# Two conditioned transformer layers with self-attention, cross-attention, rotary embedding and MLP

A Trainium2 kernel in raw Bass, and a series of changes to it. Each change is traced through the code, then its result is given.

`make_plan` lays out one list of steps for eight attention units and four MLP units on two streams, and `merged` interleaves the score cells of one unit with the front of the next and the ending of the one before. In each of `ITER` trips the engines walk this same list, GpSimd only its normalization steps: TensorE does products and transposes, VectorE normalization, maxima and residual sums, ScalarE exponentials and copies, GpSimd the reciprocal square roots. The residual `x` stays in SBUF and is updated in place by each `yT` step. Products pass through the two `ps_misc` banks, numbered by `st.use`, and through dedicated PSUM buffers for maxima, scores and attention output. Counting semaphores order the steps, and those of the loop are cleared after each trip.

## The inputs

The reference program's inputs, by name, type and shape:

~~~text
x: float32 [16, 128, 128]
cond_1024: float32 [16, 128]
ctx_1024: float32 [16, 120, 128]
L0_xcond_W_mod: float32 [128, 768]
L0_xcond_b_mod: float32 [768]
L0_xcond_W_qkv: float32 [128, 384]
L0_xcond_b_qkv: float32 [384]
L0_xcond_W_proj: float32 [128, 128]
L0_xcond_b_proj: float32 [128]
L0_xcond_W_qc: float32 [128, 128]
L0_xcond_b_qc: float32 [128]
L0_xcond_W_kvc: float32 [128, 256]
L0_xcond_b_kvc: float32 [256]
L0_xcond_W_cproj: float32 [128, 128]
L0_xcond_b_cproj: float32 [128]
L0_xcond_W_mlp1: float32 [128, 512]
L0_xcond_b_mlp1: float32 [512]
L0_xcond_W_mlp2: float32 [512, 128]
L0_xcond_b_mlp2: float32 [128]
L1_xcond_ln1_w: float32 [256, 128]
L1_xcond_ln1_b: float32 [256]
L1_xcond_ln2_w: float32 [256, 128]
L1_xcond_ln2_b: float32 [256]
L1_xcond_ln3_w: float32 [256, 128]
L1_xcond_ln3_b: float32 [256]
L1_xcond_qkv_w: float32 [384, 128]
L1_xcond_sa_out_w: float32 [128, 128]
L1_xcond_q_w: float32 [128, 128]
L1_xcond_k_w: float32 [128, 128]
L1_xcond_v_w: float32 [128, 128]
L1_xcond_ca_out_w: float32 [128, 128]
L1_xcond_ffn_w1: float32 [512, 128]
L1_xcond_ffn_b1: float32 [512]
L1_xcond_ffn_w2: float32 [128, 512]
L1_xcond_ffn_b2: float32 [128]
~~~

## The kernel

This version passes the check below.

~~~python
from contextlib import ExitStack
import numpy as np
import concourse.bass as bass
from concourse import mybir
ALU = mybir.AluOpType
ACT = mybir.ActivationFunctionType
AX_X = mybir.AxisListType.X
F32 = mybir.dt.float32
F32R = mybir.dt.float32r
P = 128
D = 128
B = 16
NS_CTX = 120
H = 16
HD = D // H
SCALE = HD ** -0.5
CB = 4
CT = CB * P
STREAMS = 2
ITER = B // (CB * STREAMS)
HG = 4
NG = H // HG
GH = H // 2
FF = 4
VW = HD + 1
WCOLS = {}
def _pack_names():
    names = [("mod", 6 * D), ("ln", 6 * D), ("condT", B),
             ("q0", D), ("k0", D), ("v0", D), ("o0", D),
             ("q1", D), ("k1", D), ("v1", D), ("o1", D), ("w1_0", FF * D), ("w2_0", FF * D),
             ("q2", D), ("q2s", D), ("k2", D), ("k2s", D), ("v2", D), ("o2", D),
             ("q3", D), ("q3s", D), ("k3", D), ("k3s", D), ("v3", D), ("o3", D),
             ("w1_1", FF * D), ("w2_1", FF * D)]
    at = 0
    for n, w in names:
        WCOLS[n] = (at, w)
        at += w
    return at
W_TOTAL = _pack_names()
W_FIRST = WCOLS["q0"][0]
W_SECOND = WCOLS["w1_0"][0]
BIAS = {n: i for i, n in enumerate(
    ["mod0", "mod1", "mod2", "mod3", "mod4", "mod5", "ln0", "ln1", "ln2", "ln3", "ln4", "ln5",
     "q0", "k0", "v0", "o0", "q1", "k1", "v1", "o1",
     "b1_0_0", "b1_0_1", "b1_0_2", "b1_0_3", "b2_0", "b1_1_0", "b1_1_1", "b1_1_2", "b1_1_3", "b2_1"])}
NB = len(BIAS)
CONST = {"ident": (0, P), "headmask": (P, H), "qmask": (P + H, 2 * GH),
         "cos": (P + H + 2 * GH, P), "sin": (P + H + 2 * GH + P, P)}
NCONST = P + H + 2 * GH + 2 * P
SHIFT_A, MULT_A, GATE_A, SHIFT_M, MULT_M, GATE_M, MULT_1, SHIFT_1, MULT_2, SHIFT_2, MULT_3, SHIFT_3 = range(12)
NV = 12
ATTN = [
    dict(eps=1e-6, mult=MULT_A, shift=SHIFT_A, cross=False, rope=False, gate=GATE_A, bias=True),
    dict(eps=1e-6, mult=None, shift=None, cross=True, rope=False, gate=None, bias=True),
    dict(eps=1e-5, mult=MULT_1, shift=SHIFT_1, cross=False, rope=True, gate=None, bias=False),
    dict(eps=1e-5, mult=MULT_2, shift=SHIFT_2, cross=True, rope=True, gate=None, bias=False),
]
MLP = [
    dict(eps=1e-6, mult=MULT_M, shift=SHIFT_M, gate=GATE_M, act="tanh"),
    dict(eps=1e-5, mult=MULT_3, shift=SHIFT_3, gate=None, act="erf"),
]
class Step:
    def __init__(self, kind, **at):
        self.kind = kind
        self.__dict__.update(at)
def make_plan():
    def front(f):
        a, s = f // STREAMS, f % STREAMS
        at = dict(f=f, a=a, s=s)
        head = [Step("ln", spec=ATTN[a], **at), Step("xT", spec=ATTN[a], **at)]
        if a == 1:
            head = [Step("cln", **at), Step("cT", **at)] + head
        head += [Step("k", **at), Step("q", **at), Step("v", **at)]
        tail = []
        for n in range(NG):
            tail.append(Step("kmask", n=n, **at))
            for b in range(CB):
                tail.append(Step("max", n=n, b=b, **at))
            if n % 2:
                tail.append(Step("mT", g=n // 2, **at))
                tail.append(Step("qmask", g=n // 2, **at))
        return head, tail
    def back(f):
        a, s = f // STREAMS, f % STREAMS
        at = dict(f=f, a=a, s=s)
        steps = []
        cells = [(b, n) for b in range(CB) for n in range(NG)]
        for i, (b, n) in enumerate(cells):
            steps.append([Step("score", b=b, n=n, i=i, **at)])
            if i >= 1:
                pb, pn = cells[i - 1]
                steps[-1].append(Step("value", b=pb, n=pn, i=i - 1, **at))
                if pn == NG - 1:
                    steps[-1].append(Step("copy", b=pb, **at))
                if pn == 0 and pb >= 1:
                    steps[-1].append(Step("norm", b=pb - 1, **at))
        end = [Step("value", b=CB - 1, n=NG - 1, i=len(cells) - 1, **at), Step("copy", b=CB - 1, **at),
               Step("norm", b=CB - 1, **at),
               Step("aT", **at), Step("o", **at), Step("yT", **at)]
        return steps, end
    def mlp(m):
        layer, s = m // STREAMS, m % STREAMS
        at = dict(m=m, a=layer, s=s)
        steps = [Step("ln", spec=MLP[layer], **at), Step("xT", spec=MLP[layer], **at)]
        steps += [Step("h", j=j, **at) for j in range(FF)]
        steps += [Step("h2", **at), Step("yT", **at)]
        if layer == 1:
            steps.append(Step("store", **at))
        return steps
    def merged(cells, ending, others):
        out = []
        cells = [c for c in cells]
        slots = len(cells)
        for i, cell in enumerate(cells):
            out += cell
            if ending:
                out += {0: ending[0:2], 1: ending[2:4], 2: ending[4:5], 3: ending[5:6]}.get(i, [])
            first = 3
            done = max(i - first + 1, 0)
            out += others[len(others) * max(done - 1, 0) // (slots - first):len(others) * done // (slots - first)]
        return out
    units = len(ATTN) * STREAMS
    plan, ending = [], []
    plan.append(Step("load"))
    h, t = front(0)
    plan += h + t
    for f in range(units):
        cells, end = back(f)
        nf = f + 1
        if nf < units:
            h, t = front(nf)
            others = h + t
            if nf // STREAMS == 2:
                others = mlp(nf % STREAMS) + others
        else:
            others = mlp(STREAMS)
        plan += merged(cells, ending, others)
        ending = end
    plan += ending + mlp(STREAMS + 1)
    seen = {}
    for st in plan:
        st.k = seen.get(st.kind, 0)
        seen[st.kind] = st.k + 1
    uses, turned = [], 0
    for st in plan:
        st.use = len(uses)
        if st.kind == "xT":
            uses.append(("xnT_ready", CB * (st.k + 1)))
        elif st.kind == "cT":
            uses.append(("cnT_ready", st.k + 1))
        elif st.kind == "q":
            uses += ([("rope_read", 4 * rope_no(st.f) + 3), ("rope_read", 4 * rope_no(st.f) + 4)]
                     if ATTN[st.a]["rope"] else [("q_ready", 3 * (st.f + 1))])
        elif st.kind == "k":
            uses += ([("rope_read", 4 * rope_no(st.f) + 1), ("rope_read", 4 * rope_no(st.f) + 2)]
                     if ATTN[st.a]["rope"] else [("k_ready", 2 * (st.f + 1))])
        elif st.kind == "v":
            uses.append(("v_ready", st.k + 1))
        elif st.kind == "mT":
            uses.append(("maxT_ready", st.k + 1))
        elif st.kind == "aT":
            uses.append(("attT_ready", st.k + 1))
        elif st.kind == "h":
            uses.append(("hT_ready", st.k + 1))
        elif st.kind in ("o", "h2"):
            turned += 1
            uses.append(("y_ready", turned))
        elif st.kind == "yT":
            uses.append(("x_ready", st.k + 1))
    return plan, uses
def rope_no(f):
    return sum(ATTN[g // STREAMS]["rope"] for g in range(f))
def block_kernel(nc, weights, biases, consts, x_in, ctx_in, ctxT_in, out):
    plan, uses = make_plan()
    with ExitStack() as ctx:
        def sb(name, shape, dt=F32):
            return ctx.enter_context(nc.sbuf_tensor(name, shape, dt))
        def sem(name):
            return ctx.enter_context(nc.semaphore(name))
        W = sb("W", [P, W_TOTAL])
        bias = sb("bias", [P, NB])
        cst = sb("cst", [P, NCONST])
        silu = sb("silu", [P, 3, B])
        vec_all = sb("vec_all", [P, B, NV])
        vec = sb("vec", [P, STREAMS * CB, NV])
        x = sb("x", [P, STREAMS, CB, D])
        craw = sb("craw", [P, STREAMS, CB, D])
        crawT = sb("crawT", [P, STREAMS, CB * NS_CTX])
        cnT = sb("cnT", [P, CB * NS_CTX])
        cn = sb("cn", [P, CB, D])
        stats = sb("stats", [P, 2, CB, 6])
        mv = sb("mv", [P, 2, CB, 2])
        vareps = sb("vareps", [P, 2, CB])
        rstd = sb("rstd", [P, 2, CB])
        minus_half = sb("minus_half", [P, CB])
        xn = sb("xn", [P, CB, D])
        xnT = sb("xnT", [P, 2, CT])
        ropeA = sb("ropeA", [P, CT])
        ropeB = sb("ropeB", [P, CT])
        QE = sb("QE", [P, 2, CT])
        Qr = sb("Qr", [P, CT], F32R)
        KE = sb("KE", [P, 2, 2, CT])
        Kd = sb("Kd", [P, H, CT], F32R)
        Qd = sb("Qd", [P, 2, H, CT])
        V = sb("V", [P, 2, CB, H, VW])
        mpadA = sb("mpadA", [P, CB, 96])
        mpadB = sb("mpadB", [P, CB, 32])
        PT = sb("PT", [P, 4, CT])
        AOs = sb("AOs", [P, 2, CT])
        rden = sb("rden", [P, 2, H])
        att = sb("att", [P, CB, D])
        attT = sb("attT", [P, CT])
        yT_sb = sb("yT_sb", [P, CT])
        hT = sb("hT", [P, FF, CT])
        ps_max = ctx.enter_context(nc.psum_tensor("ps_max", [P, 2, CT], F32))
        ps_sc = ctx.enter_context(nc.psum_tensor("ps_sc", [P, 2, CT], F32))
        ps_ao = ctx.enter_context(nc.psum_tensor("ps_ao", [P, CT], F32))
        ps_t = ctx.enter_context(nc.psum_tensor("ps_t", [P, CT], F32))
        ps_misc = ctx.enter_context(nc.psum_tensor("ps_misc", [P, 2, CT], F32))
        def w(name, j=0):
            at = WCOLS[name][0] + j * D
            return W[:, at:at + D]
        def bcol(name):
            return bias[:, BIAS[name]:BIAS[name] + 1]
        def const(name):
            at, n = CONST[name]
            return cst[:, at:at + n]
        ident, headmask, qmask = const("ident"), const("headmask"), const("qmask")
        condT = W[:, WCOLS["condT"][0]:WCOLS["condT"][0] + B]
        setup_sems = {n: sem(n) for n in
                      ["small_in", "weights_in", "rest_in", "exp_done", "silu_done", "mod_products",
                       "setup_chain", "pool_chain"]}
        ss = setup_sems
        with nc.Block() as block:
            @block.sync
            def _(sp):
                sp.dma_start(W[:, 0:W_FIRST], weights[:, 0:W_FIRST]).then_inc(ss["small_in"], 16)
                sp.dma_start(bias[:, :], biases).then_inc(ss["small_in"], 16)
                sp.dma_start(cst[:, :], consts).then_inc(ss["small_in"], 16)
                sp.dma_start(W[:, W_FIRST:W_SECOND], weights[:, W_FIRST:W_SECOND]).then_inc(ss["weights_in"], 16)
                sp.dma_start(W[:, W_SECOND:W_TOTAL], weights[:, W_SECOND:W_TOTAL]).then_inc(ss["rest_in"], 16)
            @block.gpsimd
            def _(pool):
                pool.memset(minus_half[:, :], -0.5).then_inc(ss["pool_chain"], 1)
                pool.memset(KE[:, :, :, :], 1.0).then_inc(ss["pool_chain"], 1)
                pool.memset(V[:, :, :, :, :], 1.0).then_inc(ss["pool_chain"], 1)
                pool.memset(QE[:, :, :], 0.0).then_inc(ss["pool_chain"], 1)
                pool.memset(mpadA[:, :, :], 0.0).then_inc(ss["pool_chain"], 1)
                pool.memset(mpadB[:, :, :], 0.0).then_inc(ss["pool_chain"], 1)
            @block.scalar
            def _(act):
                act.wait_ge(ss["small_in"], 48)
                act.activation(silu[:, 0, :], condT, ACT.Exp, scale=-1.0).then_inc(ss["exp_done"], 1)
            @block.vector
            def _(dve):
                chain = [0]
                def link(ins):
                    chain[0] += 1
                    ins.then_inc(ss["setup_chain"], 1)
                    dve.wait_ge(ss["setup_chain"], chain[0])
                dve.memset(ps_ao[:, :], 0.0)
                dve.wait_ge(ss["exp_done"], 1)
                link(dve.tensor_scalar(silu[:, 1, :], silu[:, 0, :], 1.0, None, ALU.add))
                link(dve.reciprocal(silu[:, 0, :], silu[:, 1, :]))
                dve.tensor_tensor(silu[:, 2, :], condT, silu[:, 0, :], ALU.mult).then_inc(ss["silu_done"], 1)
                dve.wait_ge(ss["mod_products"], 1)
                for v in range(NV):
                    name = f"mod{v}" if v < 6 else f"ln{v - 6}"
                    one = 1.0 if v in (MULT_A, MULT_M, MULT_1, MULT_2, MULT_3) else 0.0
                    dve.tensor_scalar(vec_all[:, :, v], ps_misc[:, 0, v * B:(v + 1) * B], bcol(name), one,
                                      ALU.add, ALU.add)
            @block.tensor
            def _(pe):
                pe.wait_ge(ss["silu_done"], 1)
                for v in range(NV):
                    lhs, rhs = (w("mod", v), silu[:, 2, :]) if v < 6 else (w("ln", v - 6), condT)
                    last = pe.matmul(ps_misc[:, 0, v * B:(v + 1) * B], lhs, rhs, start=True, stop=True)
                last.then_inc(ss["mod_products"], 1)
        names = ["x_in", "ctx_in", "stored", "dve_chain",
                 "var_ready", "vareps_ready", "rstd_ready", "xn_ready", "cn_ready", "xnT_ready", "cnT_ready", "misc_filled",
                 "rope_read", "rope_chain", "q_ready", "q_roped", "k_ready", "k_roped", "v_ready", "kd_ready",
                 "max_scores", "max_taken", "maxT_ready", "qd_ready",
                 "scores_ready", "probs_ready", "values_done", "sums_copied", "sums_turned", "rden_ready",
                 "att_ready", "attT_ready", "hT_ready", "y_ready", "x_ready"]
        S = {n: sem(n) for n in names}
        GROUPS = NG * CB
        def bank(n):
            return ps_misc[:, n % 2, :]
        def ns_of(st):
            return NS_CTX if ATTN[st.a]["cross"] else P
        feeds = {}
        update = {s: 0 for s in range(STREAMS)}
        normed = {s: 0 for s in range(STREAMS)}
        norms = [st for st in plan if st.kind in ("ln", "cln")]
        for number, st in enumerate(norms):
            st.norm_no = number
        for st in plan:
            if st.kind == "ln" and not hasattr(st, "m"):
                feeds[st.f] = st.k
            if st.kind == "ln" and hasattr(st, "m"):
                feeds["mlp", st.m] = st.k
            if st.kind in ("ln", "store"):
                st.after = update[st.s]
            if st.kind == "yT":
                update[st.s] = st.k + 1
                st.norms_before = normed[st.s]
            if st.kind == "ln":
                normed[st.s] = st.k + 1
        xT_use = {st.k: st.use for st in plan if st.kind == "xT"}
        v_after_cT = {st.s: st.f + 1 for st in plan if st.kind == "v" and st.a == 1}
        def key_source(st):
            if not ATTN[st.a]["cross"]:
                return xnT[:, feeds[st.f] % 2, :]
            return cnT[:, :] if st.a == 1 else crawT[:, st.s, :]
        def wait_keys(eng, f):
            if ATTN[f // STREAMS]["rope"]:
                eng.wait_ge(S["k_roped"], 2 * (rope_no(f) + 1))
            else:
                eng.wait_ge(S["k_ready"], 2 * (f + 1))
        def wait_queries(eng, f):
            if ATTN[f // STREAMS]["rope"]:
                eng.wait_ge(S["q_roped"], 3 * (rope_no(f) + 1))
            else:
                eng.wait_ge(S["q_ready"], 3 * (f + 1))
        with nc.Fori(0, ITER) as it:
            with nc.Block() as block:
                @block.sync
                def _(sp):
                    for st in plan:
                        if st.kind == "load":
                            for s in range(STREAMS):
                                sp.dma_start(x[:, s, :, :].rearrange("p b f -> p (b f)"),
                                             x_in[:, bass.ds(it * (STREAMS * CB * D) + s * CB * D, CB * D)]
                                             ).then_inc(S["x_in"], 16)
                            for s in range(STREAMS):
                                sp.dma_start(craw[0:NS_CTX, s, :, :].rearrange("p b f -> p (b f)"),
                                             ctx_in[:, bass.ds(it * (STREAMS * CB * D) + s * CB * D, CB * D)]
                                             ).then_inc(S["ctx_in"], 16)
                            sp.dma_start(crawT[:, :, :].rearrange("p s t -> p (s t)"),
                                         ctxT_in[:, bass.ds(it * (STREAMS * CB * NS_CTX), STREAMS * CB * NS_CTX)]
                                         ).then_inc(S["ctx_in"], 16)
                        elif st.kind == "store":
                            sp.wait_ge(S["x_ready"], st.after)
                            sp.dma_start(out[:, bass.ds(it * (STREAMS * CB * D) + st.s * CB * D, CB * D)],
                                         x[:, st.s, :, :].rearrange("p b f -> p (b f)")).then_inc(S["stored"], 16)
                    sp.wait_ge(S["stored"], 16 * STREAMS)
                    sp.wait_ge(S["ctx_in"], 16 * (STREAMS + 1))
                @block.vector
                def _(dve):
                    chain = [0]
                    def link(ins):
                        chain[0] += 1
                        return ins.then_inc(S["dve_chain"], 1)
                    def linked():
                        dve.wait_ge(S["dve_chain"], chain[0])
                    def norm(src, rows, dst, which, rstd_no, ready):
                        for b in range(CB):
                            link(dve.bn_stats(stats[0:rows, which, b, :], src[0:rows, b, :]))
                        linked()
                        for b in range(CB):
                            dve.bn_aggr(mv[0:rows, which, b, :],
                                        stats[0:rows, which, b, :]).then_inc(S["var_ready"], 1)
                        dve.wait_ge(S["rstd_ready"], rstd_no)
                        for b in range(CB):
                            dve.tensor_scalar(dst[0:rows, b, :], src[0:rows, b, :], mv[0:rows, which, b, 0:1],
                                              rstd[0:rows, which, b:b + 1], ALU.subtract,
                                              ALU.mult).then_inc(ready, 1)
                    def rope(st, ns, dst_lo, dst_hi, ready, extra=None):
                        n = CB * ns
                        if st.kind == "q":
                            dve.wait_ge(S["k_roped"], 2 * (rope_no(st.f) + 1))
                        elif rope_no(st.f):
                            dve.wait_ge(S["q_roped"], 3 * rope_no(st.f))
                        dve.wait_ge(S["misc_filled"], st.use + 1)
                        for src, dst, table in ((bank(st.use), ropeA, "cos"), (bank(st.use + 1), ropeB, "sin")):
                            if table == "sin":
                                dve.wait_ge(S["misc_filled"], st.use + 2)
                            dve.tensor_tensor(dst[:, 0:n].rearrange("p (b t) -> p b t", b=CB),
                                              src[:, 0:n].rearrange("p (b t) -> p b t", b=CB),
                                              const(table)[:, None, 0:ns].to_broadcast([P, CB, ns]),
                                              ALU.mult).then_inc(S["rope_read"], 1)
                        dve.wait_ge(S["rope_read"], 4 * rope_no(st.f) + (2 if st.kind == "k" else 4))
                        dve.tensor_tensor(dst_lo, ropeA[0:64, 0:n], ropeB[0:64, 0:n], ALU.add).then_inc(ready, 1)
                        dve.tensor_tensor(dst_hi, ropeA[64:128, 0:n], ropeB[64:128, 0:n],
                                          ALU.add).then_inc(ready, 1)
                        if extra is not None:
                            dve.tensor_tensor(extra, ropeA[:, 0:n], ropeB[:, 0:n], ALU.add).then_inc(ready, 1)
                    outputs = 0
                    for st in plan:
                        if st.kind == "load":
                            link(dve.tensor_copy(vec[:, :, :].rearrange("p b v -> p (b v)"),
                                                 vec_all[:, :, :].rearrange("p b v -> p (b v)")[
                                                     :, bass.ds(it * (STREAMS * CB * NV), STREAMS * CB * NV)]))
                        elif st.kind == "ln":
                            if st.after:
                                dve.wait_ge(S["x_ready"], st.after)
                            else:
                                dve.wait_ge(S["x_in"], 16 * STREAMS)
                            if st.k:
                                dve.wait_ge(S["misc_filled"], xT_use[st.k - 1] + 1)
                            norm(x[:, st.s, :, :], P, xn, 0, st.norm_no + 1, S["xn_ready"])
                        elif st.kind == "cln":
                            dve.wait_ge(S["ctx_in"], 16 * (STREAMS + 1))
                            if st.k:
                                dve.wait_ge(S["cnT_ready"], st.k)
                            norm(craw[:, st.s, :, :], NS_CTX, cn, 1, st.norm_no + 1, S["cn_ready"])
                        elif st.kind == "xT":
                            dve.wait_ge(S["misc_filled"], st.use + 1)
                            linked()
                            src, dst = bank(st.use), xnT[:, st.k % 2, :]
                            for b in range(CB):
                                o, i = dst[:, b * P:(b + 1) * P], src[:, b * P:(b + 1) * P]
                                if st.spec["mult"] is None:
                                    dve.tensor_copy(o, i).then_inc(S["xnT_ready"], 1)
                                else:
                                    c, m, sh = st.s * CB + b, st.spec["mult"], st.spec["shift"]
                                    dve.tensor_scalar(o, i, vec[:, c, m:m + 1], vec[:, c, sh:sh + 1],
                                                      ALU.mult, ALU.add).then_inc(S["xnT_ready"], 1)
                        elif st.kind == "k" and ATTN[st.a]["rope"]:
                            n = CB * ns_of(st)
                            dve.wait_ge(S["scores_ready"], GROUPS * (st.f - 1))
                            dve.wait_ge(S["kd_ready"], NG * st.f)
                            rope(st, ns_of(st), KE[0:64, st.f % 2, 0, 0:n], KE[64:128, st.f % 2, 1, 0:n],
                                 S["k_roped"])
                        elif st.kind == "q" and ATTN[st.a]["rope"]:
                            dve.wait_ge(S["max_scores"], GROUPS * st.f)
                            rope(st, P, QE[0:64, 0, :], QE[64:128, 1, :], S["q_roped"], Qr[:, :])
                        elif st.kind == "max":
                            ns = ns_of(st)
                            dve.wait_ge(S["max_scores"], st.k + 1)
                            dst = (mpadA[:, st.b, 64 + HG * st.n:64 + HG * st.n + HG] if st.n < NG // 2 else
                                   mpadB[:, st.b, HG * (st.n - NG // 2):HG * (st.n - NG // 2) + HG])
                            dve.tensor_reduce(dst, ps_max[:, st.k % 2, 0:HG * ns].rearrange(
                                "p (h k) -> p h k", h=HG), AX_X, ALU.max, negate=True).then_inc(S["max_taken"], 1)
                        elif st.kind == "mT":
                            dve.wait_ge(S["misc_filled"], st.use + 1)
                            if st.g == 0:
                                ins = dve.tensor_copy(QE[64:96, 0, :], bank(st.use)[64:96, :])
                            else:
                                ins = dve.tensor_copy(QE[0:32, 1, :], bank(st.use)[0:32, :])
                            ins.then_inc(S["maxT_ready"], 1)
                        elif st.kind == "qmask":
                            wait_queries(dve, st.f)
                            dve.wait_ge(S["maxT_ready"], st.k + 1)
                            if st.f >= 2:
                                dve.wait_ge(S["scores_ready"], GROUPS * (st.f - 1))
                            for j in range(GH):
                                h = GH * st.g + j
                                ins = dve.tensor_scalar(Qd[:, st.f % 2, h, :], QE[:, st.g, :],
                                                        qmask[:, h:h + 1], None, ALU.mult)
                                if h % HG == HG - 1:
                                    ins.then_inc(S["qd_ready"], 1)
                        elif st.kind == "norm":
                            turned = ps_t[:, :].rearrange("p (n c r) -> p (n c) r", n=NG, c=HG)
                            dve.wait_ge(S["sums_turned"], st.k + 1)
                            dve.reciprocal(rden[:, st.k % 2, :], turned[:, :, HD]).then_inc(S["rden_ready"], 1)
                            dve.wait_ge(S["rden_ready"], st.k + 1)
                            if st.b == 0 and st.f:
                                dve.wait_ge(S["attT_ready"], st.f)
                            dve.tensor_tensor(att[:, st.b, :].rearrange("p (h d) -> p h d", h=H),
                                              turned[:, :, 0:HD],
                                              rden[:, st.k % 2, :][:, :, None].to_broadcast([P, H, HD]),
                                              ALU.mult).then_inc(S["att_ready"], 1)
                        elif st.kind in ("o", "h2"):
                            if st.kind == "o":
                                gate = ATTN[st.a]["gate"]
                                add = bcol(f"o{st.a}") if ATTN[st.a]["bias"] else None
                            else:
                                gate, add = MLP[st.a]["gate"], bcol(f"b2_{st.a}")
                            dve.wait_ge(S["misc_filled"], st.use + 1)
                            src = bank(st.use)
                            if gate is not None:
                                for b in range(CB):
                                    c = st.s * CB + b
                                    ins = dve.tensor_scalar(yT_sb[:, b * P:(b + 1) * P], src[:, b * P:(b + 1) * P],
                                                            add, vec[:, c, gate:gate + 1], ALU.add, ALU.mult)
                            elif add is not None:
                                ins = dve.tensor_scalar(yT_sb[:, :], src, add, None, ALU.add)
                            else:
                                ins = dve.tensor_copy(yT_sb[:, :], src)
                            ins.then_inc(S["y_ready"], 1)
                        elif st.kind == "yT":
                            dve.wait_ge(S["misc_filled"], st.use + 1)
                            dve.wait_ge(S["xn_ready"], CB * st.norms_before)
                            flat = x[:, st.s, :, :].rearrange("p b f -> p (b f)")
                            dve.tensor_tensor(flat, bank(st.use), flat, ALU.add).then_inc(S["x_ready"], 1)
                @block.gpsimd
                def _(pool):
                    for st in norms:
                        rows, which, eps = (P, 0, st.spec["eps"]) if st.kind == "ln" else (NS_CTX, 1, 1e-6)
                        pool.wait_ge(S["var_ready"], CB * (st.norm_no + 1))
                        pool.tensor_scalar(vareps[0:rows, which, :], mv[0:rows, which, :, 1], eps, None,
                                           ALU.add).then_inc(S["vareps_ready"], 1)
                        pool.wait_ge(S["vareps_ready"], st.norm_no + 1)
                        pool.tensor_tensor(rstd[0:rows, which, :], vareps[0:rows, which, :],
                                           minus_half[0:rows, :], ALU.pow).then_inc(S["rstd_ready"], 1)
                @block.scalar
                def _(act):
                    for st in plan:
                        if st.kind == "cT":
                            act.wait_ge(S["misc_filled"], st.use + 1)
                            if st.k:
                                act.wait_ge(S["v_ready"], v_after_cT[st.k - 1])
                            act.activation(cnT[:, :], bank(st.use)[:, 0:CB * NS_CTX],
                                           ACT.Copy).then_inc(S["cnT_ready"], 1)
                        elif st.kind == "k" and not ATTN[st.a]["rope"]:
                            n = CB * ns_of(st)
                            act.wait_ge(S["misc_filled"], st.use + 1)
                            if st.f >= 2:
                                act.wait_ge(S["scores_ready"], GROUPS * (st.f - 1))
                            for g in range(2):
                                r = slice(64 * g, 64 * g + 64)
                                act.activation(KE[r, st.f % 2, g, 0:n], bank(st.use)[r, 0:n], ACT.Identity,
                                               bias=bcol(f"k{st.a}")[r, :]).then_inc(S["k_ready"], 1)
                        elif st.kind == "q" and not ATTN[st.a]["rope"]:
                            act.wait_ge(S["misc_filled"], st.use + 1)
                            if st.f:
                                act.wait_ge(S["qd_ready"], NG * st.f)
                                act.wait_ge(S["max_scores"], GROUPS * st.f)
                            for g in range(2):
                                r = slice(64 * g, 64 * g + 64)
                                act.activation(QE[r, g, :], bank(st.use)[r, :], ACT.Identity,
                                               bias=bcol(f"q{st.a}")[r, :]).then_inc(S["q_ready"], 1)
                            act.activation(Qr[:, :], bank(st.use), ACT.Identity,
                                           bias=bcol(f"q{st.a}")).then_inc(S["q_ready"], 1)
                        elif st.kind == "v":
                            ns = ns_of(st)
                            act.wait_ge(S["misc_filled"], st.use + 1)
                            if st.f >= 2:
                                act.wait_ge(S["values_done"], GROUPS * (st.f - 1))
                            act.activation(V[0:ns, st.f % 2, :, :, 0:HD],
                                           bank(st.use)[0:ns, :].rearrange("p (b h d) -> p b h d", b=CB, h=H),
                                           ACT.Copy).then_inc(S["v_ready"], 1)
                        elif st.kind == "kmask":
                            n = CB * ns_of(st)
                            wait_keys(act, st.f)
                            if st.f:
                                act.wait_ge(S["max_scores"], GROUPS * (st.f - 1) + CB * (st.n + 1))
                            for h in range(HG * st.n, HG * st.n + HG):
                                ins = act.activation(Kd[:, h, 0:n], KE[:, st.f % 2, h // GH, 0:n], ACT.Copy,
                                                     scale=headmask[:, h:h + 1])
                            ins.then_inc(S["kd_ready"], 1)
                        elif st.kind == "score":
                            ns = ns_of(st)
                            act.wait_ge(S["scores_ready"], st.k + 1)
                            if st.k >= 4:
                                act.wait_ge(S["values_done"], st.k - 3)
                            act.activation(PT[0:ns, st.k % 4, :], ps_sc[0:ns, st.k % 2, :], ACT.Exp,
                                           scale=SCALE).then_inc(S["probs_ready"], 1)
                        elif st.kind == "copy":
                            act.wait_ge(S["values_done"], HG * (st.k + 1))
                            if st.k >= 2:
                                act.wait_ge(S["sums_turned"], st.k - 1)
                            act.activation(AOs[:, st.k % 2, :], ps_ao[:, :], ACT.Copy).then_inc(S["sums_copied"], 1)
                        elif st.kind == "aT":
                            act.wait_ge(S["misc_filled"], st.use + 1)
                            if ATTN[st.a]["bias"]:
                                ins = act.activation(attT[:, :], bank(st.use), ACT.Identity, bias=bcol(f"v{st.a}"))
                            else:
                                ins = act.activation(attT[:, :], bank(st.use), ACT.Copy)
                            ins.then_inc(S["attT_ready"], 1)
                        elif st.kind == "h":
                            act.wait_ge(S["misc_filled"], st.use + 1)
                            act.activation(hT[:, st.j, :], bank(st.use),
                                           ACT.Gelu_apprx_tanh if MLP[st.a]["act"] == "tanh" else ACT.Gelu,
                                           bias=bcol(f"b1_{st.a}_{st.j}")).then_inc(S["hT_ready"], 1)
                @block.tensor
                def _(pe):
                    filled = [0]
                    def fill(n):
                        if n >= 2:
                            pe.wait_ge(S[uses[n - 2][0]], uses[n - 2][1])
                    def turn(src, use, rows=P):
                        for b in range(CB):
                            last = pe.transpose(bank(use)[:, b * rows:(b + 1) * rows], src[0:rows, b, :],
                                                ident[0:rows, 0:rows])
                        last.then_inc(S["misc_filled"], 1)
                    for st in plan:
                        if st.kind == "load":
                            pe.wait_ge(ss["weights_in"], 16)
                        elif st.kind == "xT":
                            fill(st.use)
                            pe.wait_ge(S["xn_ready"], CB * (st.k + 1))
                            turn(xn, st.use)
                        elif st.kind == "cT":
                            fill(st.use)
                            pe.wait_ge(S["cn_ready"], CB * (st.k + 1))
                            turn(cn, st.use, NS_CTX)
                        elif st.kind in ("k", "q"):
                            n = CB * (ns_of(st) if st.kind == "k" else P)
                            if st.kind == "k":
                                if st.a == 0 or st.a == 2:
                                    pe.wait_ge(S["xnT_ready"], CB * (feeds[st.f] + 1))
                                elif st.a == 1:
                                    pe.wait_ge(S["cnT_ready"], st.s + 1)
                                else:
                                    pe.wait_ge(S["ctx_in"], 16 * (STREAMS + 1))
                                if st.a >= 2:
                                    pe.wait_ge(ss["rest_in"], 16)
                                src = key_source(st)
                            else:
                                pe.wait_ge(S["xnT_ready"], CB * (feeds[st.f] + 1))
                                src = xnT[:, feeds[st.f] % 2, :]
                            forms = ["", "s"] if ATTN[st.a]["rope"] else [""]
                            for i, form in enumerate(forms):
                                fill(st.use + i)
                                pe.matmul(bank(st.use + i)[:, 0:n], w(f"{st.kind}{st.a}{form}"), src[:, 0:n],
                                          start=True, stop=True).then_inc(S["misc_filled"], 1)
                        elif st.kind == "v":
                            ns = ns_of(st)
                            fill(st.use)
                            src = key_source(st)
                            for b in range(CB):
                                last = pe.matmul(bank(st.use)[0:ns, b * D:(b + 1) * D], src[:, b * ns:(b + 1) * ns],
                                                 w(f"v{st.a}"), start=True, stop=True)
                            last.then_inc(S["misc_filled"], 1)
                        elif st.kind == "max":
                            ns = ns_of(st)
                            if st.b == 0:
                                pe.wait_ge(S["kd_ready"], NG * st.f + st.n + 1)
                            if st.b == 0 and st.n == 0:
                                wait_queries(pe, st.f)
                            if st.k >= 2:
                                pe.wait_ge(S["max_taken"], st.k - 1)
                            pe.matmul(ps_max[:, st.k % 2, 0:HG * ns], Qr[:, st.b * P:(st.b + 1) * P],
                                      Kd[:, HG * st.n:HG * (st.n + 1), st.b * ns:(st.b + 1) * ns],
                                      start=True, stop=True).then_inc(S["max_scores"], 1)
                        elif st.kind == "mT":
                            fill(st.use)
                            pe.wait_ge(S["max_taken"], GROUPS * st.f + GROUPS // 2 * (st.g + 1))
                            src, rows = (mpadA, 96) if st.g == 0 else (mpadB, 32)
                            for b in range(CB):
                                last = pe.transpose(bank(st.use)[0:rows, b * P:(b + 1) * P], src[:, b, :], ident)
                            last.then_inc(S["misc_filled"], 1)
                        elif st.kind == "score":
                            ns, g = ns_of(st), st.n // (NG // 2)
                            if st.b == 0:
                                pe.wait_ge(S["qd_ready"], NG * st.f + st.n + 1)
                            if st.b == 0 and st.n == 0:
                                wait_keys(pe, st.f)
                            if st.k >= 2:
                                pe.wait_ge(S["probs_ready"], st.k - 1)
                            pe.matmul(ps_sc[0:ns, st.k % 2, :], KE[:, st.f % 2, g, st.b * ns:(st.b + 1) * ns],
                                      Qd[:, st.f % 2, HG * st.n:HG * (st.n + 1), st.b * P:(st.b + 1) * P],
                                      start=True, stop=True).then_inc(S["scores_ready"], 1)
                        elif st.kind == "value":
                            ns = ns_of(st)
                            pe.wait_ge(S["probs_ready"], st.k + 1)
                            if st.b == 0 and st.n == 0:
                                pe.wait_ge(S["v_ready"], st.f + 1)
                            if st.n == 0 and st.k:
                                pe.wait_ge(S["sums_copied"], st.k // NG)
                            for c in range(HG):
                                last = pe.matmul(ps_ao[32 * c:32 * c + VW, st.n * P:(st.n + 1) * P],
                                                 V[0:ns, st.f % 2, st.b, HG * st.n + c, :],
                                                 PT[0:ns, st.k % 4, c * P:(c + 1) * P], start=True, stop=True)
                            last.then_inc(S["values_done"], 1)
                        elif st.kind == "norm":
                            pe.wait_ge(S["sums_copied"], st.k + 1)
                            if st.k:
                                pe.wait_ge(S["att_ready"], st.k)
                            for n in range(NG):
                                last = pe.transpose(ps_t[:, n * P:(n + 1) * P], AOs[:, st.k % 2, n * P:(n + 1) * P],
                                                    ident)
                            last.then_inc(S["sums_turned"], 1)
                        elif st.kind == "aT":
                            fill(st.use)
                            pe.wait_ge(S["att_ready"], CB * (st.f + 1))
                            turn(att, st.use)
                        elif st.kind == "o":
                            fill(st.use)
                            pe.wait_ge(S["attT_ready"], st.k + 1)
                            pe.matmul(bank(st.use), w(f"o{st.a}"), attT[:, :], start=True,
                                      stop=True).then_inc(S["misc_filled"], 1)
                        elif st.kind == "h":
                            fill(st.use)
                            pe.wait_ge(S["xnT_ready"], CB * (feeds["mlp", st.m] + 1))
                            if st.k == 0:
                                pe.wait_ge(ss["rest_in"], 16)
                            pe.matmul(bank(st.use), w(f"w1_{st.a}", st.j), xnT[:, feeds["mlp", st.m] % 2, :],
                                      start=True, stop=True).then_inc(S["misc_filled"], 1)
                        elif st.kind == "h2":
                            fill(st.use)
                            pe.wait_ge(S["hT_ready"], FF * (st.m + 1))
                            for j in range(FF):
                                last = pe.matmul(bank(st.use), w(f"w2_{st.a}", j), hT[:, j, :], start=(j == 0),
                                                 stop=(j == FF - 1))
                            last.then_inc(S["misc_filled"], 1)
                        elif st.kind == "yT":
                            fill(st.use)
                            pe.wait_ge(S["y_ready"], st.k + 1)
                            for b in range(CB):
                                last = pe.transpose(bank(st.use)[:, b * P:(b + 1) * P], yT_sb[:, b * P:(b + 1) * P],
                                                    ident)
                            last.then_inc(S["misc_filled"], 1)
            with nc.Block() as block:
                @block.sync
                def _(sp):
                    for n in names:
                        sp.sem_clear(S[n])
def _constants():
    c = np.zeros((P, NCONST), np.float32)
    p = np.arange(P)
    at = CONST["ident"][0]
    c[p, at + p] = 1.0
    c[p, CONST["headmask"][0] + p // HD] = 1.0
    at = CONST["qmask"][0]
    for g in range(2):
        for j in range(GH):
            lo = 64 * g + HD * j
            c[lo:lo + HD, at + GH * g + j] = 1.0
            c[64 * (1 - g) + j, at + GH * g + j] = 1.0
    half = HD // 2
    inv = (1.0 / np.float32(10000.0) ** (np.arange(half, dtype=np.float32) / half)).astype(np.float32)
    ang = (np.arange(P, dtype=np.float32)[None, :] * inv[p % half][:, None]).astype(np.float32)
    at = CONST["cos"][0]
    c[:, at:at + P] = np.cos(ang)
    at = CONST["sin"][0]
    c[:, at:at + P] = np.sin(ang) * np.where(p % HD < half, -1.0, 1.0)[:, None].astype(np.float32)
    return c
def kernel(**inputs):
    import concourse.bacc as _bacc
    from concourse.bass_utils import run_bass_kernel_spmd as _run
    i = {n: np.asarray(a) for n, a in inputs.items()}
    L0, L1 = "L0_xcond_", "L1_xcond_"
    def blocks(a):
        return a.reshape(-1, P, a.shape[1]).transpose(1, 0, 2).reshape(P, -1)
    swap = (np.arange(D) // HD) * HD + (np.arange(D) + HD // 2) % HD
    qkv0, kvc0 = i[L0 + "W_qkv"], i[L0 + "W_kvc"]
    qkv1 = i[L1 + "qkv_w"].T
    parts = {
        "mod": i[L0 + "W_mod"],
        "ln": np.concatenate([i[L1 + f"ln{n}_w"].T for n in (1, 2, 3)], axis=1),
        "condT": i["cond_1024"].T,
        "q0": qkv0[:, 0:D], "k0": qkv0[:, D:2 * D], "v0": qkv0[:, 2 * D:], "o0": i[L0 + "W_proj"],
        "q1": i[L0 + "W_qc"], "k1": kvc0[:, 0:D], "v1": kvc0[:, D:], "o1": i[L0 + "W_cproj"],
        "w1_0": i[L0 + "W_mlp1"], "w2_0": blocks(i[L0 + "W_mlp2"]),
        "q2": qkv1[:, 0:D], "q2s": qkv1[:, 0:D][:, swap], "k2": qkv1[:, D:2 * D],
        "k2s": qkv1[:, D:2 * D][:, swap], "v2": qkv1[:, 2 * D:], "o2": i[L1 + "sa_out_w"].T,
        "q3": i[L1 + "q_w"].T, "q3s": i[L1 + "q_w"].T[:, swap], "k3": i[L1 + "k_w"].T,
        "k3s": i[L1 + "k_w"].T[:, swap], "v3": i[L1 + "v_w"].T, "o3": i[L1 + "ca_out_w"].T,
        "w1_1": i[L1 + "ffn_w1"].T, "w2_1": blocks(i[L1 + "ffn_w2"].T),
    }
    weights = np.concatenate([parts[n] for n in WCOLS], axis=1)
    bq = i[L0 + "b_qkv"].reshape(3, D)
    bkv = i[L0 + "b_kvc"].reshape(2, D)
    biases = np.concatenate([
        i[L0 + "b_mod"].reshape(6, D), i[L1 + "ln1_b"].reshape(2, D), i[L1 + "ln2_b"].reshape(2, D),
        i[L1 + "ln3_b"].reshape(2, D), bq, i[L0 + "b_proj"][None], i[L0 + "b_qc"][None], bkv,
        i[L0 + "b_cproj"][None], i[L0 + "b_mlp1"].reshape(FF, D), i[L0 + "b_mlp2"][None],
        i[L1 + "ffn_b1"].reshape(FF, D), i[L1 + "ffn_b2"][None]], axis=0).T
    arrays = {
        "weights": weights, "biases": biases, "consts": _constants(),
        "x_in": i["x"].transpose(1, 0, 2).reshape(P, B * D),
        "ctx_in": i["ctx_1024"].transpose(1, 0, 2).reshape(NS_CTX, B * D),
        "ctxT_in": i["ctx_1024"].transpose(2, 0, 1).reshape(D, B * NS_CTX),
    }
    arrays = {n: np.ascontiguousarray(a) for n, a in arrays.items()}
    nc = _bacc.Bacc("TRN2", target_bir_lowering=False, num_devices=1)
    args = [nc.dram_tensor(n, a.shape, F32, kind="ExternalInput").ap() for n, a in arrays.items()]
    out = nc.dram_tensor("out", (P, B * D), F32, kind="ExternalOutput").ap()
    block_kernel(nc, *args, out)
    r = _run(nc, [arrays], core_ids=[0])
    return np.ascontiguousarray(np.asarray(r.results[0]["out"]).reshape(P, B, D).transpose(1, 0, 2))
~~~

## The check

Each version is built for the chip and then run in the instruction-level simulator with its race detector on. The run must end, and the outputs must be finite and agree with the reference within bounds. A version can fail by a data race (a PSUM bank conflict among them), a semaphore race, a deadlock, NaN or inf, wrong values, a read of memory that it has not written, or a refusal by the build. The simulator fills memory that was never written with NaN and refuses most reads of bytes that still belong to an earlier tile.

## Change 1, to the kernel above

~~~diff
--- before.py
+++ after.py
@@ -115,9 +115,8 @@
             out += cell
             if ending:
                 out += {0: ending[0:2], 1: ending[2:4], 2: ending[4:5], 3: ending[5:6]}.get(i, [])
-            first = 3
-            done = max(i - first + 1, 0)
-            out += others[len(others) * max(done - 1, 0) // (slots - first):len(others) * done // (slots - first)]
+            lo, hi = len(others) * max(i - 1, 0) // (slots - 1), len(others) * i // (slots - 1)
+            out += others[lo:hi]
         return out
     units = len(ATTN) * STREAMS
     plan, ending = [], []
~~~

The change makes `merged` spread the steps of `others` over slots 1 to 15 of the score cells, where they were spread from slot 3. Two things are to be checked: whether each `ln` still comes in the plan after the `yT` whose sum in `x` it must read, so that `st.after` counts it, and whether the `ps_misc` bank order in `uses` agrees with the order in which every engine takes the steps.

In the merge for `back(1)`, `ending` comes from unit 0 and `others` is `front(2)`; both units belong to stream 0. `front(2)` has 31 steps that begin with `cln`, `cT`, `ln`, `xT`. The new bounds give slot 1 `others[0:2]` and slot 2 `others[2:4]`, so `ln` and `xT` stand in slot 2. The `yT` of unit 0 is `ending[5:6]`, in slot 3.

The plan loop therefore reaches this `ln` with `update[0]` still 0. `st.after` is 0, and the only wait of VectorE that concerns the contents of `x` is `x_in` at 32. `norm` reads the loaded `x` without the self-attention sum. The `yT` add waits for `xn_ready` at `CB * st.norms_before`, which counts this `ln`, so it follows the read cleanly: the order is definite, but it is the wrong one.

`uses` is built from the finished plan, every engine that touches the banks walks that plan, and `fill` waits on `uses[n - 2]`, so the bank order agrees. The cross-attention input lacks a residual term, and wrong values reach `out`.

Verdict: it gives wrong values.

Result: the version gave wrong values.

~~~text
output 0 (16, 128, 128): relative error 1.945e-01 (under 2e-2 is asked for); farthest at (6, 16, 46): 3.1991453170776367 for 0.5372474193572998
~~~

## Change 2, to the kernel above

~~~diff
--- before.py
+++ after.py
@@ -481,7 +481,6 @@
                             ins.then_inc(S["y_ready"], 1)
                         elif st.kind == "yT":
                             dve.wait_ge(S["misc_filled"], st.use + 1)
-                            dve.wait_ge(S["xn_ready"], CB * st.norms_before)
                             flat = x[:, st.s, :, :].rearrange("p b f -> p (b f)")
                             dve.tensor_tensor(flat, bank(st.use), flat, ALU.add).then_inc(S["x_ready"], 1)
                 @block.gpsimd
~~~

The change removes the vector engine's wait on `xn_ready` before the `yT` step adds into `x` in place. Two things are to be checked: whether `misc_filled` at `st.use + 1` implies that the earlier `tensor_scalar` reads of `x[:, st.s]` in `norm` are complete, and whether the `bn_stats` reads of that same part of `x` are complete before the add writes it.

Each of the four `tensor_scalar` reads that `norm` makes for an `ln` raises `xn_ready` by 1. TensorE's `xT` waits for `CB * (st.k + 1)` before it transposes `xn`. In `merged`, an ending's `yT` is placed in slot 3 ahead of that slot's `others`, which start there, and slot 15 exhausts `others`. An MLP's own `yT` follows its `xT` in the list. So no `yT` falls between an `ln` and its `xT`.

TensorE therefore passes the `xn_ready` wait of every earlier `ln` before it issues the `yT` transposes. Each use raises `misc_filled` once, and the Trainium skill's TensorE page says that matmuls complete in program order. `misc_filled` at `st.use + 1` thus implies those `tensor_scalar` reads are complete.

The four `bn_stats` each raise `dve_chain`, and `linked()` waits for all of them on VectorE before `bn_aggr` is issued. VectorE passes that wait before it reaches the later `yT`, so these reads are complete too. The `store` DMA of a stream comes after that stream's last `yT`, so the in-place add has no pending reader of `x`.

Verdict: it passes the check.

Result: the version passed the check.

## Change 3, on top of change 2

~~~diff
--- before.py
+++ after.py
@@ -115,9 +115,8 @@
             out += cell
             if ending:
                 out += {0: ending[0:2], 1: ending[2:4], 2: ending[4:5], 3: ending[5:6]}.get(i, [])
-            first = 3
-            done = max(i - first + 1, 0)
-            out += others[len(others) * max(done - 1, 0) // (slots - first):len(others) * done // (slots - first)]
+            lo, hi = len(others) * max(i - 1, 0) // (slots - 1), len(others) * i // (slots - 1)
+            out += others[lo:hi]
         return out
     units = len(ATTN) * STREAMS
     plan, ending = [], []
@@ -290,7 +289,6 @@
             return NS_CTX if ATTN[st.a]["cross"] else P
         feeds = {}
         update = {s: 0 for s in range(STREAMS)}
-        normed = {s: 0 for s in range(STREAMS)}
         norms = [st for st in plan if st.kind in ("ln", "cln")]
         for number, st in enumerate(norms):
             st.norm_no = number
@@ -303,9 +301,6 @@
                 st.after = update[st.s]
             if st.kind == "yT":
                 update[st.s] = st.k + 1
-                st.norms_before = normed[st.s]
-            if st.kind == "ln":
-                normed[st.s] = st.k + 1
         xT_use = {st.k: st.use for st in plan if st.kind == "xT"}
         v_after_cT = {st.s: st.f + 1 for st in plan if st.kind == "v" and st.a == 1}
         def key_source(st):
~~~

The change spreads `others` in `merged` over slots 1 to 15 and deletes the `normed` and `norms_before` bookkeeping. Two things are to be checked: whether nothing left in the kernel reads `normed` or `norms_before`, and whether every `ln` stands in the plan after the `yT` that completes the `x` it normalizes, so that `st.after` makes it wait for that update.

`norms_before` fed only a wait that the version it starts from no longer has, and `normed` fed only `norms_before`. Nothing left reads either name, so the first place holds.

In the merge for `back(7)`, `others` is `mlp(2)` with 9 steps and `ending` comes from unit 6; both use stream 0. The bounds give slot 1 nothing, slot 2 `others[0:1]`, which is `ln`, slot 3 nothing, and slot 4 `xT`. Unit 6's `yT` is in slot 3, between them. VectorE therefore issues four `tensor_scalar` reads of `x[:, 0]` and then the add that writes `x[:, 0]`.

That add waits only for `misc_filled`. TensorE's wait for this `ln`'s `xn_ready` sits at `xT` in slot 4, after the `yT` transposes. `linked()` covers `bn_stats`, but nothing covers the `tensor_scalar` reads, and the Trainium skill's VectorE page says the drain is no data-visibility fence. The write of `x` races. `ln` before `yT` also normalizes a stale `x`, but outputs are compared only after the run.

Verdict: it fails with a data race.

Result: the version failed with a data race.

~~~text
RaceCondition: Single-core race (core 0)
WRITE(x) without proper synchronization with prior op READ(x) which is DVE instruction #603, but this WRITE is only synchronized with DVE instructions through #602.
Prior Instruction I-1139 : DVE TensorScalarPtr wait:S[rstd_ready]>=13 out=[dt.float32@xn_set:[[512, 128], [1, 128]]] in=[dt.float32@x_set:[[1024, 128], [1, 128]], dt.float32@mv_set:[[16, 128], [1, 1]], dt.float32@rstd_set:[[8, 128], [1, 1]]] op0=AluOpType.subtract reverse0=False op1=AluOpType.mult reverse1=False apply_transpose=False is_tensor_scalar_addr=False is_scalar_tensor_tensor=False is_tensor_tensor_scan=False negate_second_output=False  update:S[xn_ready]++1
[cut]
~~~

## Change 4, to the kernel above

This one passes the check and is taken as given; later changes start from it.

~~~diff
--- before.py
+++ after.py
@@ -86,10 +86,10 @@
         steps = []
         cells = [(b, n) for b in range(CB) for n in range(NG)]
         for i, (b, n) in enumerate(cells):
-            steps.append([Step("score", b=b, n=n, i=i, **at)])
+            steps.append([Step("score", b=b, n=n, **at)])
             if i >= 1:
                 pb, pn = cells[i - 1]
-                steps[-1].append(Step("value", b=pb, n=pn, i=i - 1, **at))
+                steps[-1].append(Step("value", b=pb, n=pn, **at))
                 if pn == NG - 1:
                     steps[-1].append(Step("copy", b=pb, **at))
                 if pn == 0 and pb >= 1:
~~~

## Change 5, on top of change 4

~~~diff
--- before.py
+++ after.py
@@ -60,9 +60,19 @@
     dict(eps=1e-5, mult=MULT_3, shift=SHIFT_3, gate=None, act="erf"),
 ]
 class Step:
-    def __init__(self, kind, **at):
+    def __init__(self, kind, a=None, s=None, f=None, m=None, b=None, n=None, g=None, j=None, spec=None):
         self.kind = kind
-        self.__dict__.update(at)
+        self.a = a
+        self.s = s
+        self.f = f
+        self.m = m
+        self.b = b
+        self.n = n
+        self.g = g
+        self.j = j
+        self.spec = spec
+        self.k = 0
+        self.use = 0
 def make_plan():
     def front(f):
         a, s = f // STREAMS, f % STREAMS
@@ -94,7 +104,7 @@
                     steps[-1].append(Step("copy", b=pb, **at))
                 if pn == 0 and pb >= 1:
                     steps[-1].append(Step("norm", b=pb - 1, **at))
-        end = [Step("value", b=CB - 1, n=NG - 1, i=len(cells) - 1, **at), Step("copy", b=CB - 1, **at),
+        end = [Step("value", b=CB - 1, n=NG - 1, **at), Step("copy", b=CB - 1, **at),
                Step("norm", b=CB - 1, **at),
                Step("aT", **at), Step("o", **at), Step("yT", **at)]
         return steps, end
@@ -295,9 +305,9 @@
         for number, st in enumerate(norms):
             st.norm_no = number
         for st in plan:
-            if st.kind == "ln" and not hasattr(st, "m"):
+            if st.kind == "ln" and st.m is None:
                 feeds[st.f] = st.k
-            if st.kind == "ln" and hasattr(st, "m"):
+            if st.kind == "ln" and st.m is not None:
                 feeds["mlp", st.m] = st.k
             if st.kind in ("ln", "store"):
                 st.after = update[st.s]
~~~

The change gives `Step` a fixed list of fields with defaults, drops the last `i` keyword, and replaces the `hasattr` tests on `m` with comparisons to `None`. Two things are to be checked: whether every `Step` call passes only keywords that the new signature names, and whether the `None` tests fill `feeds` with the same keys and counts for attention and `mlp` steps, `m` equal to 0 included.

The keywords at the `Step` calls are `f`, `a`, `s` or `m`, `a`, `s` from `at`, plus `spec`, `n`, `b`, `g` and `j`. The score loop passes only `b` and `n` beside `at`, and the last `value` step loses its `i` in this diff. `load` passes none. The new signature names all nine keywords, so every call binds. `k` and `use` begin at 0 and are overwritten for each step in `make_plan`; `norm_no`, `after` and `norms_before` are still assigned later as ordinary attributes.

`front` never passes `m`, so its eight `ln` steps have `st.m is None` and fill `feeds[0]` to `feeds[7]`. `mlp` is called with 0, 1, 2 and 3. The test is `is not None`, not truth, so `m` equal to 0 fills `feeds["mlp", 0]` like the other three. Each entry takes `st.k`, counted over the same plan order.

The readers `feeds[st.f]` and `feeds["mlp", st.m]` find the same 12 entries. The `xnT` slots, at `% 2`, and the `xnT_ready` waits keep their values.

Verdict: it passes the check.

Result: the version passed the check.
